# A change to a kernel

A Trainium2 kernel in Tile for eight cores. Each change is traced through the code before it is run; then its result is given, and at the end why.

## The inputs

From the reference program:

~~~python
kernel_name = 'mk_xattn_ffn_d2_seqx_r8_e5055e'
~~~

The reference program's inputs, by name, type and shape, before any split over the cores:

~~~text
x: bfloat16 [32, 128, 128]
ctx_1024: bfloat16 [32, 128, 128]
L0_xattn_Wi_w: bfloat16 [8, 384]
L0_xattn_Wi_b: bfloat16 [8]
L0_xattn_Wf_w: bfloat16 [8, 384]
L0_xattn_Wf_b: bfloat16 [8]
L0_xattn_gn_w: bfloat16 [128]
L0_xattn_gn_b: bfloat16 [128]
L0_ffn_gate_w: bfloat16 [128, 8]
L0_ffn_w1: bfloat16 [8, 128, 512]
L0_ffn_w2: bfloat16 [8, 512, 128]
L1_xattn_w_q: bfloat16 [128, 1024]
L1_xattn_w_k: bfloat16 [128, 1024]
L1_xattn_w_v: bfloat16 [128, 1024]
L1_xattn_w_o: bfloat16 [1024, 128]
L1_ffn_Win: bfloat16 [128, 64]
L1_ffn_bin_: bfloat16 [64]
L1_ffn_W1: bfloat16 [64, 16]
L1_ffn_b1: bfloat16 [64, 16]
L1_ffn_W2: bfloat16 [64, 16]
L1_ffn_b2: bfloat16 [64]
L1_ffn_Wout: bfloat16 [64, 128]
L1_ffn_bout: bfloat16 [128]
~~~

## The kernel

This version passes the check below. Parts that the changes do not touch are left out, as marked.

~~~python
import concourse.bass as bass
import concourse.tile as tile
from concourse import mybir
A = mybir.AluOpType
AF = mybir.ActivationFunctionType
AX = mybir.AxisListType
F32 = mybir.dt.float32
BF = mybir.dt.bfloat16
FH = mybir.dt.float16
I32 = mybir.dt.int32
PSUM = bass.MemoryType.PSUM
def input_shard_spec():
    cores = ("core_a", "core_b", "hbm")
    return {"x": (cores, None, None), "ctx_1024": (cores, None, None)}
class Ps:
    def __init__(self, dt=F32):
        self.dt = dt
        self.t = None
    def __getitem__(self, k):
        return self.t[k] if self.dt == F32 else self.t[:].bitcast(self.dt)[k]
class Order:
    HOP, PEN, LOOK, MARGIN, FEED = 0.17, 0.2, 0.9, 2.0, 4200
    SAME = {"PE": 0.0, "DVE": 0.07, "ACT": 0.1, "POOL": 0.1}
    def __init__(self, nbanks):
        self.ops, self.nbanks = [], nbanks
        self.bias = 0.0
        self.feed = None
    def op(self, alts, r=(), w=(), after=0.0):
        self.ops.append(dict(alts=alts, r=list(r), w=list(w), bias=self.bias, after=after, i=len(self.ops)))
    def issue(self, banks):
        ops = self.ops
        lastw, readers = {}, {}
# ... lines 33 to 65 left out
        while todo:
# ... lines 67 to 131 left out
            for k in need:
                b = min((b for b in range(self.nbanks) if bank_free[b] <= t), key=lambda b: bank_free[b])
                bank_free[b] = 1e9
                hold[k] = b
                k.t = banks[b]
            end = t + alt[1]
            free[e] = end
            done[i], eng_of[i] = end, e
            for k in o["ps"]:
                users[k] -= 1
                if not users[k]:
                    bank_free[hold[k]] = end + self.HOP
            for x in o["succ"]:
                left[x] -= 1
            todo.discard(i)
            if e == "PE":
                fed.append((t, alt[1] / 0.00052))
            alt[2]()
        return max(done.values())
def kernel(tc, ins, outs):
    nc = tc.nc
    out = outs[0]
    V, S, G, T = nc.vector, nc.scalar, nc.gpsimd, nc.tensor
    NB = 4
    EPS = 1e-5
    with (
        tc.sbuf_pool(name="const", bufs=1) as cp,
        tc.psum_pool(name="ps", bufs=1) as pp,
    ):
        banks = [pp.tile([128, 512], F32, name=f"bank{k}") for k in range(8)]
        ctr = [0]
        def sb(shape, dt, name="t"):
            ctr[0] += 1
            return cp.tile(shape, dt, name=f"{name}_{ctr[0]}")
        ctx = cp.tile([128, NB, 128], BF, name="ctx")
        xs = cp.tile([128, NB, 128], BF, name="xs")
        wg = cp.tile([16, 384], BF, name="wg")
        gb = cp.tile([128, 2], BF, name="gb")
        gnw = cp.tile([128, 128], BF, name="gnw")
        gnb = cp.tile([128, 128], BF, name="gnb")
        wk = cp.tile([128, 1024], BF, name="wk")
        wv = cp.tile([128, 1024], BF, name="wv")
        wq = cp.tile([128, 1024], BF, name="wq")
        wo = cp.tile([128, 8, 128], BF, name="wo")
        wgate = cp.tile([128, 8], BF, name="wgate")
        w1 = [cp.tile([128, 2, 512], BF, name=f"w1_{e}") for e in range(4)]
        w2 = [cp.tile([128, 2, 4, 128], BF, name=f"w2_{e}") for e in range(4)]
        win = cp.tile([128, 64], BF, name="win")
        wout2 = cp.tile([128, 128], BF, name="wout2")
        b2col = cp.tile([128, 1], BF, name="b2col")
        w1b = cp.tile([128, 64, 16], BF, name="w1b")
        fcol = cp.tile([128, 3, 8], BF, name="fcol")
        bincol = cp.tile([128, 1], BF, name="bincol")
        boutb = cp.tile([128, 128], BF, name="boutb")
        dma = nc.sync.dma_start
        dma(out=xs[:], in_=ins["x"].rearrange("b s d -> s b d"))
        nc.scalar.dma_start(out=ctx[:], in_=ins["ctx_1024"].rearrange("b s d -> s b d"))
# ... lines 189 to 213 left out
        Q = Order(7)
        def pe(n, cols, fn, r=(), w=(), after=0.0):
            Q.op([("PE", n * max(0.036, cols * 0.00052), fn)], r, w, after)
        def dve(dur, fn, r=(), w=(), after=0.0):
            Q.op([("DVE", dur, fn)], r, w, after)
        def act(dur, fn, r=(), w=(), after=0.0):
            Q.op([("ACT", dur, fn)], r, w, after)
        def pool(dur, fn, r=(), w=(), after=0.0):
            Q.op([("POOL", dur, fn)], r, w, after)
        def either(alts, r=(), w=(), after=0.0):
            Q.op(alts, r, w, after)
        def evac(n, out_, in_, r, w, after=0.0):
            either([("ACT", 0.06 + 0.00083 * n, lambda: S.copy(out=out_(), in_=in_())), ("DVE", 0.07 + 0.00104 * n, lambda: V.tensor_copy(out=out_(), in_=in_()))], r, w, after)
        S.preload_act_table_set("natural_log_exp_and_others")
# ... lines 228 to 231 left out
        identf = sb([128, 128], F32, "identf")
        identb = sb([128, 128], BF, "identb")
# ... lines 234 to 240 left out
        pool(0.23, lambda: G.tensor_copy(out=identb[:], in_=identf[:]), ["identf"], ["identb"])
        pool(0.23, lambda: G.tensor_copy(out=identh[:], in_=identf[:]), ["identf"], ["identh"])
# ... lines 243 to 245 left out
        warm = sb([128, 128], BF, "warm")
        V.memset(warm[:], 1.0)
        Q.feed = lambda: T.matmul(out=banks[7][:, 0:128], lhsT=warm[:], rhs=warm[:], start=True, stop=True)
        def ln(src, b, nb, dst, rk, wk_, after=0.0):
            st = sb([128, nb, 6], F32, "st")
            mv = sb([128, nb, 2], F32, "mv")
# ... lines 252 to 259 left out
            def norm(E, i):
                E.tensor_scalar(out=dst[:, i, :], in0=src[:, b + i, :], scalar1=mv[:, i, 0:1], scalar2=rs[:, i : i + 1], op0=A.subtract, op1=A.mult)
# ... lines 262 to 266 left out
        def ctx_tr():
            for b in range(NB):
                T.transpose(out=pt0[:, b * 128 : (b + 1) * 128], in_=ctx[:, b, :], identity=identb[:])
# ... lines 270 to 280 left out
        def wg_tr():
            for k in range(3):
                T.transpose(out=pw[:, k * 16 : (k + 1) * 16], in_=wg[:, k * 128 : (k + 1) * 128], identity=identb[0:16, 0:16])
# ... lines 284 to 295 left out
        def gates():
            for b in range(NB):
                for g in range(2):
                    o = pgv()[32 * b : 32 * b + 32, g, :]
                    bs = slice(b * 128, (b + 1) * 128)
                    T.matmul(out=o, lhsT=wgc[:, g, :, :], rhs=ctxT[:, bs], start=True, stop=False, tile_position=(0, 32 * b))
                    T.matmul(out=o, lhsT=wgq[:, g, :, :], rhs=qEO[:, 0, bs], start=False, stop=False, tile_position=(0, 32 * b))
                    T.matmul(out=o, lhsT=wgq[:, g, :, :], rhs=qEO[:, 1, bs], start=False, stop=True, tile_position=(0, 32 * b))
        pe(24, 32, gates, ["wgc", "wgq", "qE", "qO", "ctxT"], [pg])
        absf, minf, cs, av, Mx = [sb([128, 128], F32, n) for n in ("absf", "minf", "cs", "av", "Mx")]
# ... lines 306 to 308 left out
        act(0.16, lambda: S.activation(out=absf[:], in_=absf[:], func=AF.Exp, scale=-1.0), ["abs"], ["abs2"])
        act(0.16, lambda: S.activation(out=absf[:], in_=absf[:], func=AF.Ln, bias=1.0, scale=1.0), ["abs2"], ["abs3"])
        dve(0.26, lambda: V.tensor_scalar(out=minf[:], in0=pgv()[:, 1, :], scalar1=gbf[:, 1:2], scalar2=0.0, op0=A.add, op1=A.min), [pg, "gbf"], ["minf"])
        dve(0.32, lambda: V.tensor_tensor_scan(out=cs[:], data0=minf[:], data1=absf[:], initial=0.0, op0=A.add, op1=A.subtract), ["minf", "abs3"], ["cs"])
        dve(0.26, lambda: V.scalar_tensor_tensor(out=av[:], in0=pgv()[:, 0, :], scalar=gbf[:, 0:1], in1=cs[:], op0=A.add, op1=A.subtract), [pg, "cs", "gbf"], ["av"])
        dve(0.32, lambda: V.tensor_tensor_scan(out=Mx[:], data0=av[:], data1=av[:], initial=-3.0e38, op0=A.max, op1=A.max), ["av"], ["Mx"])
        dve(0.2, lambda: V.scalar_tensor_tensor(out=T3[:, 2, :], in0=cs[:], scalar=-1.0, in1=Mx[:], op0=A.mult, op1=A.subtract), ["cs", "Mx"], [("T3", 2)])
        dve(0.13, lambda: V.tensor_scalar(out=rsum[:], in0=Mx[:, 127:128], scalar1=Mx[:, 0:1], scalar2=0.5, op0=A.add, op1=A.mult), ["Mx"], ["rsum"])
        dve(0.2, lambda: V.tensor_scalar(out=T3[:, 0, :], in0=av[:], scalar1=rsum[:], scalar2=None, op0=A.subtract), ["av", "rsum"], [("T3", 0)])
        dve(0.2, lambda: V.tensor_scalar(out=T3[:, 1, :], in0=Mx[:], scalar1=rsum[:], scalar2=-1.0, op0=A.subtract, op1=A.mult), ["Mx", "rsum"], [("T3", 1)])
        p3 = Ps()
        for k in (2, 0, 1):
            pe(1, 512, lambda k=k: T.transpose(out=p3[:, k * 128 : (k + 1) * 128], in_=T3[:, k, :], identity=identf[:]), [("T3", k)], [p3])
        wez = sb([128, 3, NB, 8], F32, "wez")
        act(0.13, lambda: S.activation(out=wez[:], in_=p3[:, 0:384].rearrange("p (k b r h) -> p k b r h", k=3, b=4, r=4)[:, :, :, 0, :], func=AF.Exp), [p3], ["wez"])
        zv1 = sb([128, NB, 8], F32, "zv1")
        pool(0.15, lambda: G.tensor_scalar(out=zv1[:], in0=wez[:, 2, :, :], scalar1=1.0, scalar2=1e-6, op0=A.mult, op1=A.add), ["wez"], ["zv1"])
        hm = sb([128, 32], F32, "hm")
        ctxc = sb([128, 32, 16], F32, "ctxc")
        ctxv = ctx[:].rearrange("p b (h e) -> p (b h) e", h=8)
        dve(0.6, lambda: V.reduce_sum(out=hm[:], in_=ctxv, axis=AX.X), [], ["hm"], 2.9)
        dve(0.6, lambda: V.scalar_tensor_tensor(out=ctxc[:], in0=hm[:].unsqueeze(2).broadcast_to([128, 32, 16]), scalar=-1.0 / 16, in1=ctxv, op0=A.mult, op1=A.add), ["hm"], ["ctxc"])
        vw = sb([128, 32, 17], BF, "vw")
        wv_ = wez[:, 0, :, :].rearrange("p b h -> p (b h)")
        xb = sb([128, NB, 128], F32, "xb")
        pool(1.1, lambda: G.tensor_tensor(out=xb[:], in0=xs[:], in1=gnb[:].unsqueeze(1).broadcast_to([128, NB, 128]), op=A.add), [], ["xb"], 6.6)
        x1 = sb([128, NB, 128], F32, "x1")
        def l0attn(b0, nb):
            k0 = 8 * b0
            nk = 8 * nb
            C = sb([128, 4, nb, 2, 128], FH, "C")
            for gg in range(2):
                bts = [Ps(), Ps()]
                def sc(gg=gg, bts=bts):
                    for bb in range(nb):
                        for u in range(2):
                            g = 2 * gg + u
                            ps = slice(32 * g, 32 * g + 32)
                            bs = slice((b0 + bb) * 128, (b0 + bb + 1) * 128)
                            T.matmul(out=bts[u][:, bb * 256 : (bb + 1) * 256].rearrange("p (e i) -> p e i", e=2), lhsT=ctxT[ps, bs], rhs=qEO[ps, :, bs], start=True, stop=True, tile_position=(32 * g, 0))
                pe(nb, 256, sc, ["ctxT", "qE", "qO"], bts)
                for u in range(2):
                    g = 2 * gg + u
                    Cv = C[:, g, :, :, :].rearrange("p b e i -> p (b e) i")
                    evac(256 * nb, lambda Cv=Cv: Cv.rearrange("p k i -> p (k i)"), lambda bt=bts[u]: bt[:, 0 : 256 * nb], [bts[u]], [("C", b0, g)])
                    pool(0.05 + 0.27 * nb, lambda Cv=Cv: G.affine_select(out=Cv, in_=Cv, pattern=[[0, 2 * nb], [1, 128]], compare_op=A.is_ge, fill=0.0, base=0, channel_multiplier=-1), [("C", b0, g)], [("Cm", b0, g)])
            vs = slice(k0, k0 + nk)
            dve(0.07 + 0.133 * nb, lambda: V.tensor_tensor(out=vw[:, vs, 0:16], in0=ctxc[:, vs, :], in1=wv_[:, vs].unsqueeze(2).broadcast_to([128, nk, 16]), op=A.mult), ["ctxc", "wez"], [("vw", b0)])
            pool(0.13, lambda: G.tensor_copy(out=vw[:, vs, 16], in_=wv_[:, vs]), ["wez"], [("vw1", b0)])
            ph = Ps()
            phv = lambda: ph[:, 0 : 17 * nk].rearrange("p (k e) -> p k e", e=17)
            for h2 in range(4):
                def pv(h2=h2):
                    for bb in range(nb):
                        for e in range(2):
                            h = 2 * h2 + e
                            T.matmul(out=phv()[:, bb * 8 + h, :], lhsT=C[:, h2, bb, e, :], rhs=vw[:, (b0 + bb) * 8 + h, :], start=True, stop=True)
                pe(2 * nb, 128, pv, [("Cm", b0, h2), ("vw", b0), ("vw1", b0)], [ph])
            Hs = sb([128, nk, 17], F32, "Hs")
            sq = sb([128, nk, 16], F32, "sq")
            sm = sb([128, 6, nk], F32, "smt")
            Hg = sb([128, nb, 8, 16], F32, "Hg")
            ho = sb([128, nk, 16], F32, "ho")
            ev = wez[:, 1, b0 : b0 + nb, :].rearrange("p b h -> p (b h)")
            zv = zv1[:, b0 : b0 + nb, :].rearrange("p b h -> p (b h)")
            u = object()
            K = lambda n: (u, n)
            dve(0.07 + 0.0177 * nk / 2 * 2, lambda: V.tensor_tensor(out=Hs[:], in0=phv(), in1=ev.unsqueeze(2).broadcast_to([128, nk, 17]), op=A.mult), [ph, "wez"], [K("Hs")])
            act(0.06 + 0.0135 * nk, lambda: S.activation(out=sq[:], in_=Hs[:, :, 0:16], func=AF.Square), [K("Hs")], [K("sq")])
            pool(0.1 + 0.033 * nk, lambda: G.tensor_tensor(out=Hg[:], in0=Hs[:, :, 0:16].rearrange("p (b h) e -> p b h e", b=nb), in1=gnw[:].rearrange("p (h e) -> p h e", h=8).unsqueeze(1).broadcast_to([128, nb, 8, 16]), op=A.mult), [K("Hs")], [K("Hg")])
            dve(0.09, lambda: V.scalar_tensor_tensor(out=sm[:, 0, :], in0=Hs[:, :, 16], scalar=-1.0, in1=Hs[:, :, 16], op0=A.mult, op1=A.max), [K("Hs")], [K(0)])
            dve(0.09, lambda: V.scalar_tensor_tensor(out=sm[:, 0, :], in0=sm[:, 0, :], scalar=1e-6, in1=zv, op0=A.add, op1=A.max), [K(0), "zv1"], [K(1)])
            dve(0.17, lambda: V.reciprocal(out=sm[:, 1, :], in_=sm[:, 0, :]), [K(1)], [K(2)])
            dve(0.09, lambda: V.tensor_tensor(out=sm[:, 3, :], in0=sm[:, 1, :], in1=sm[:, 1, :], op=A.mult), [K(2)], [K(3)])
            dve(0.07 + 0.017 * nk, lambda: V.reduce_sum(out=sm[:, 2, :], in_=sq[:], axis=AX.X), [K("sq")], [K(4)])
            dve(0.09, lambda: V.tensor_tensor(out=sm[:, 3, :], in0=sm[:, 2, :], in1=sm[:, 3, :], op=A.mult), [K(3), K(4)], [K(5)])
            act(0.2, lambda: S.activation(out=sm[:, 4, :], in_=sm[:, 3, :], func=AF.Ln, bias=epsc[:], scale=1.0 / 16), [K(5)], [K(6)])
            act(0.11, lambda: S.activation(out=sm[:, 4, :], in_=sm[:, 4, :], func=AF.Exp, scale=-0.5), [K(6)], [K(7)])
            dve(0.09, lambda: V.tensor_tensor(out=sm[:, 5, :], in0=sm[:, 4, :], in1=sm[:, 1, :], op=A.mult), [K(7), K(2)], [K(8)])
            dve(0.07 + 0.017 * nk, lambda: V.tensor_tensor(out=ho[:], in0=Hg[:].rearrange("p b h e -> p (b h) e"), in1=sm[:, 5, :].unsqueeze(2).broadcast_to([128, nk, 16]), op=A.mult), [K(8), K("Hg")], [K("ho")])
            hov = ho[:].rearrange("p (b h) e -> p b (h e)", b=nb)
            bsl = slice(b0, b0 + nb)
            dve(0.07 + 0.017 * nk, lambda: V.tensor_tensor(out=x1[:, bsl, :], in0=hov, in1=xb[:, bsl, :], op=A.add), [K("ho"), "xb"], [("x1", b0 + i) for i in range(nb)])
        kT = sb([128, 8, 512], BF, "kT")
        Vx = sb([128, NB, 16, 65], BF, "Vx")
        pool(0.28, lambda: G.memset(Vx[:, :, :, 64:65], 1.0), [], ["Vx1"])
        def kproj(p):
            bt = Ps()
            pe(1, 512, lambda: T.matmul(out=bt[:], lhsT=wk[:, p * 128 : (p + 1) * 128], rhs=ctxT[:], start=True, stop=True), ["ctxT"], [bt], 8.0)
            evac(512, lambda: kT[:, p, :], lambda: bt[:], [bt], [("kT", p)])
        def vproj(b, u):
            bt = Ps()
            pe(1, 512, lambda: T.matmul(out=bt[:], lhsT=ctxT[:, b * 128 : (b + 1) * 128], rhs=wv[:, u * 512 : (u + 1) * 512], start=True, stop=True), ["ctxT"], [bt], 9.0)
            evac(512, lambda: Vx[:, b, 8 * u : 8 * u + 8, 0:64], lambda: bt[:].rearrange("p (h e) -> p h e", h=8), [bt], [("Vx", b, u)])
        x2 = sb([128, NB, 128], F32, "x2")
        def lnT(src, b0, nb, nm):
            n = sb([128, nb, 128], FH, "n" + nm)
            nT = sb([128, nb * 128], FH, "nT" + nm)
            u = object()
            ln(src, b0, nb, n, lambda i: (nm, b0 + i), lambda i: (u, i))
            pt = Ps(FH)
            for i in range(nb):
                pe(1, 128, lambda i=i: T.transpose(out=pt[:, i * 128 : (i + 1) * 128], in_=n[:, i, :], identity=identh[:]), [(u, i)], [pt])
            either([("DVE", 0.07 + 0.067 * nb, lambda: V.tensor_copy(out=nT[:], in_=pt[:, 0 : nb * 128])), ("ACT", 0.06 + 0.107 * nb, lambda: S.copy(out=nT[:], in_=pt[:, 0 : nb * 128]))], [pt], [(u, "T")])
            return nT, (u, "T")
        def ffn0(b0, nb):
            nT, kN = lnT(x1, b0, nb, "x1")
            u = object()
            K = lambda *n: (u,) + n
            W = nb * 128
            EC = 4 // nb
# ... lines 420 to 424 left out
            def logits():
                for i in range(nb):
                    T.matmul(out=pl[:, i * 8 : (i + 1) * 8], lhsT=nT[:, i * 128 : (i + 1) * 128], rhs=wgate[:], start=True, stop=True)
# ... lines 428 to 439 left out
            for e in range(8):
                h = sb([128, 4, W], BF, "h")
                for c2 in range(nb):
                    bt = Ps()
                    cn = 4 // nb
                    def up(e=e, c2=c2, bt=bt, cn=cn):
                        for k in range(cn):
                            c = cn * c2 + k
                            T.matmul(out=bt[:, k * W : (k + 1) * W], lhsT=w1[e // 2][:, e % 2, c * 128 : (c + 1) * 128], rhs=nT[:], start=True, stop=True)
# ... lines 449 to 451 left out
                if e % EC == 0:
                    py = Ps()
                pyv = lambda py=py: py[:].rearrange("p (e b d) -> p e b d", e=EC, b=nb)
                def down(e=e, h=h, pyv=pyv):
                    for i in range(nb):
                        for c in range(4):
                            T.matmul(out=pyv()[:, e % EC, i, :], lhsT=h[:, c, i * 128 : (i + 1) * 128], rhs=w2[e // 2][:, e % 2, c, :], start=(c == 0), stop=(c == 3))
                pe(4 * nb, 128, down, [K("h", e, c2) for c2 in range(nb)], [py], 9.9 + 0.75 * e)
                if e % EC == EC - 1:
                    q = e // EC
                    ty = sb([128, EC, nb, 128], BF, "ty")
                    dve(0.6, lambda ty=ty, pyv=pyv, q=q: V.tensor_tensor(out=ty[:], in0=pyv(), in1=cmb[:, :, EC * q : EC * q + EC].rearrange("p b e -> p e b").unsqueeze(3).broadcast_to([128, EC, nb, 128]), op=A.mult), [py] + [K("cmb", i) for i in range(nb)], [K("ty", q)])
                    tys[q] = ty
            pz = Ps()
            nq = 8 // EC
            def comb(q):
                for k in range(EC):
                    T.matmul(out=pz[:, 0:W], lhsT=identb[:], rhs=tys[q][:, k, :, :].rearrange("p b d -> p (b d)"), start=(q == 0 and k == 0), stop=(q == nq - 1 and k == EC - 1))
            def comb0():
                for q in range(nq - 1):
                    comb(q)
            pe(8 - EC, W, comb0, [K("ty", q) for q in range(nq - 1)], [pz])
            pe(EC, W, lambda: comb(nq - 1), [K("ty", nq - 1)], [pz])
            for i in range(nb):
                dve(0.27, lambda i=i: V.scalar_tensor_tensor(out=x2[:, b0 + i, :], in0=pz[:, i * 128 : (i + 1) * 128], scalar=gs[:, i, 1:2], in1=x1[:, b0 + i, :], op0=A.mult, op1=A.add), [pz, K("rc", i), ("x1", b0 + i)], [("x2", b0 + i)])
        x3 = sb([128, NB, 128], F32, "x3")
        rl = sb([128, NB, 16], F32, "rl")
        def l1attn(b0, nb):
            nT, kN = lnT(x2, b0, nb, "x2")
            u = object()
            K = lambda *n: (u,) + n
            W = nb * 128
            qT = sb([128, 8, W], BF, "qT")
            PB = 4 // nb
            for t in range(2 * nb):
                bt = Ps()
                def qp(t=t, bt=bt):
                    for k in range(PB):
                        p = PB * t + k
                        T.matmul(out=bt[:, k * W : (k + 1) * W], lhsT=wq[:, p * 128 : (p + 1) * 128], rhs=nT[:], start=True, stop=True)
                pe(PB, W, qp, [kN], [bt], 16.0)
                qv = qT[:, PB * t : PB * t + PB, :].rearrange("p u t -> p (u t)")
                either([("ACT", 0.48, lambda qv=qv, bt=bt: S.mul(out=qv, in_=bt[:], mul=0.125)), ("DVE", 0.6, lambda qv=qv, bt=bt: V.tensor_scalar(out=qv, in0=bt[:], scalar1=0.125, scalar2=None, op0=A.mult))], [bt], [K("q", p) for p in range(PB * t, PB * t + PB)])
            for i in range(nb):
                b = b0 + i
                bs = slice(b * 128, (b + 1) * 128)
                Os = sb([128, 8, 2, 64], BF, "Os")
                for t in range(2):
                    PT = sb([128, 2, 4, 128], BF, "PT")
                    bts = [Ps(), Ps()]
                    def sc(t=t, bts=bts, bs=bs, i=i):
                        for k in range(4):
                            for e in range(2):
                                ps = slice(64 * e, 64 * e + 64)
                                T.matmul(out=bts[e][:, k * 128 : (k + 1) * 128], lhsT=kT[ps, 4 * t + k, bs], rhs=qT[ps, 4 * t + k, i * 128 : (i + 1) * 128], start=True, stop=True, tile_position=(64 * e, 0))
                    pe(4, 128, sc, [("kT", p) for p in range(4 * t, 4 * t + 4)] + [K("q", p) for p in range(4 * t, 4 * t + 4)], bts)
                    for e in range(2):
                        act(0.48, lambda PT=PT, e=e, bt=bts[e]: S.activation(out=PT[:, e, :, :].rearrange("p u i -> p (u i)"), in_=bt[:], func=AF.Exp), [bts[e]], [K("PT", i, t, e)])
                        bo = Ps()
                        bov = lambda bo=bo: bo[:, 0:260].rearrange("p (u c) -> p u c", u=4)
                        def pvm(t=t, e=e, b=b, PT=PT, bov=bov):
                            for k in range(4):
                                T.matmul(out=bov()[:, k, :], lhsT=PT[:, e, k, :], rhs=Vx[:, b, 2 * (4 * t + k) + e, :], start=True, stop=True)
                        pe(4, 65, pvm, [K("PT", i, t, e), ("Vx", b, t), "Vx1"], [bo])
                        rlv = rl[:, b, 8 * t + 4 * e : 8 * t + 4 * e + 4]
                        dve(0.1, lambda rlv=rlv, bov=bov: V.reciprocal(out=rlv, in_=bov()[:, :, 64]), [bo], [("rl", b, t, e)])
                        dve(0.34, lambda rlv=rlv, bov=bov, Os=Os, t=t, e=e: V.tensor_tensor(out=Os[:, 4 * t : 4 * t + 4, e, :], in0=bov()[:, :, 0:64], in1=rlv.unsqueeze(2).broadcast_to([128, 4, 64]), op=A.mult), [bo, ("rl", b, t, e)], [K("Os", i, t, e)])
                OT = sb([128, 8, 128], BF, "OT")
                pw_ = Ps()
                for t in range(2):
                    po = Ps(BF)
                    def ot(t=t, po=po, Os=Os):
                        for k in range(4):
                            T.transpose(out=po[:, k * 128 : (k + 1) * 128], in_=Os[:, 4 * t + k, :, :].rearrange("p e c -> p (e c)"), identity=identb[:])
                    pe(4, 128, ot, [K("Os", i, t, 0), K("Os", i, t, 1)], [po])
                    ov = lambda OT=OT, t=t: OT[:, 4 * t : 4 * t + 4, :].rearrange("p u i -> p (u i)")
                    either([("DVE", 0.34, lambda ov=ov, po=po: V.tensor_copy(out=ov(), in_=po[:, 0:512])), ("ACT", 0.48, lambda ov=ov, po=po: S.copy(out=ov(), in_=po[:, 0:512]))], [po], [K("OT", i, t)])
                for t in range(2):
                    def wom(OT=OT, pw_=pw_, t=t):
                        for p in range(4 * t, 4 * t + 4):
                            T.matmul(out=pw_[:, 0:128], lhsT=OT[:, p, :], rhs=wo[:, p, :], start=(p == 0), stop=(p == 7))
                    pe(4, 128, wom, [K("OT", i, t)], [pw_])
                dve(0.2, lambda b=b, pw_=pw_: V.tensor_tensor(out=x3[:, b, :], in0=pw_[:, 0:128], in1=x2[:, b, :], op=A.add), [pw_, ("x2", b)], [("x3", b)])
        winE = sb([128, 8, 2, 64], BF, "winE")
        binf = sb([128, 1], F32, "binf")
# ... lines 537 to 543 left out
        def consts():
            LT = 20.0
            perm = lambda t: t[:].rearrange("p m (u c) -> p c u m", u=2)
            pool(0.14, lambda: G.tensor_copy(out=bf_[:], in_=fcol[:]), [], ["bf_"], LT)
            pool(0.12, lambda: G.tensor_copy(out=binf[:], in_=bincol[:]), [], ["binf"], LT)
            pool(0.16, lambda: G.tensor_scalar(out=bE[:], in0=bf_[:, 0, :], scalar1=binf[:], scalar2=None, op0=A.mult), ["bf_", "binf"], ["bE"])
            pool(0.14, lambda: G.tensor_tensor(out=bEb[:], in0=bE[:], in1=bf_[:, 1, :], op=A.add), ["bE", "bf_"], ["bEb"])
            pool(0.16, lambda: G.tensor_scalar(out=nbE[:], in0=bEb[:], scalar1=-1.0, scalar2=0.0, op0=A.mult, op1=A.add), ["bEb"], ["nbE"])
            for k in range(8):
                pool(0.46, lambda k=k: G.tensor_tensor(out=winE[:, k, :, :], in0=win[:].unsqueeze(1).broadcast_to([128, 2, 64]), in1=perm(w1b)[:, k, :, :], op=A.mult), [], ["winE"], LT)
            pool(1.85, lambda: G.tensor_tensor(out=w2e[:], in0=wout2[:].unsqueeze(1).broadcast_to([128, 8, 128]), in1=bf_[:, 2, :].unsqueeze(2).broadcast_to([128, 8, 128]), op=A.mult), ["bf_"], ["w2e"], LT)
            pr = Ps()
            pc = Ps()
            def row():
                for k in range(8):
                    T.matmul(out=pr[0:1, 0:128], lhsT=bEb[:, k : k + 1], rhs=w2e[:, k, :], start=(k == 0), stop=False)
                T.matmul(out=pr[0:1, 0:128], lhsT=b2col[0:64, :], rhs=wout2[0:64, :], start=False, stop=True)
            pe(9, 128, row, ["bEb", "w2e"], [pr], LT)
            act(0.17, lambda: S.copy(out=crow[:], in_=pr[0:1, 0:128]), [pr], ["crow"])
            pe(1, 512, lambda: T.matmul(out=pc[:, 0:128], lhsT=ones[0:1, :], rhs=crow[:], start=True, stop=True), ["crow"], [pc])
            dve(0.2, lambda: V.tensor_tensor(out=fcst[:], in0=pc[:, 0:128], in1=boutb[:], op=A.add), [pc], ["fcst"])
        mine = sb([128, NB, 128], BF, "mine")
        def ffn1(b0, nb):
            nT, kN = lnT(x3, b0, nb, "x3")
            bsl = slice(b0, b0 + nb)
            w = nb * 128
            u = object()
            K = lambda *n: (u,) + n
            xc = sb([128, nb, 128], F32, "xc")
            pool(0.1 + 0.31 * nb, lambda: G.tensor_tensor(out=xc[:], in0=x3[:, bsl, :], in1=fcst[:].unsqueeze(1).broadcast_to([128, nb, 128]), op=A.add), ["fcst"] + [("x3", b0 + i) for i in range(nb)], [K("xc")])
            hh = sb([128, 8, w], BF, "hh")
            pf = Ps()
            cn = 4 // nb
            for t in range(2 * nb):
                bt = Ps()
                def up(t=t, bt=bt):
                    for k in range(cn):
                        c = t * cn + k
                        T.matmul(out=bt[:, k * w : (k + 1) * w], lhsT=winE[:, c, :, :].rearrange("p u m -> p (u m)"), rhs=nT[:], start=True, stop=True)
                pe(4, 128, up, [kN, "winE"], [bt])
                cl = slice(t * cn, (t + 1) * cn)
                dve(0.6, lambda cl=cl, bt=bt: V.tensor_tensor(out=hh[:, cl, :], in0=bt[:].rearrange("p (c t) -> p c t", c=cn), in1=nbE[:, cl].unsqueeze(2).broadcast_to([128, cn, w]), op=A.max), [bt, "nbE"], [K("hh", t)])
            def fin():
                for bb in range(nb):
                    for c in range(8):
                        T.matmul(out=pf[:, bb * 128 : (bb + 1) * 128], lhsT=hh[:, c, bb * 128 : (bb + 1) * 128], rhs=w2e[:, c, :], start=(c == 0), stop=(c == 7))
            pe(8 * nb, 128, fin, [K("hh", t) for t in range(2 * nb)] + ["w2e"], [pf])
            dve(0.07 + 0.133 * nb, lambda: V.tensor_tensor(out=mine[:, bsl, :], in0=pf[:, 0:w].rearrange("p (b d) -> p b d", b=nb), in1=xc[:], op=A.add), [pf, K("xc")], [("mine", b0)])
        every = sb([128, 8 * 512], BF, "every")
        outv = out.rearrange("(r b) s d -> s r b d", r=8)
        pieces = [(0, 1), (1, 1), (2, 1), (3, 1)]
        with tc.collective(replica_groups=[list(range(8))], shared_outs=[every[:]], sems=len(pieces)) as cc:
            def slot(k):
                b, nb = pieces[k]
                return every[:, b * 1024 : (b + nb) * 1024].rearrange("p (r f) -> p r f", r=8)
            def send(k):
                b, nb = pieces[k]
                cc.remote_dma_broadcast_einops(slot(k), mine[:, b : b + nb, :].rearrange("p b d -> p (b d)"), remote_sem=cc.sems[k], repeat="R p f -> S p R f")
            def recv(k):
                b, nb = pieces[k]
                cc.wait_inc(cc.sems[k], 16, acquire=[slot(k)])
                for bb in range(nb):
                    nc.sync.dma_start(out=outv[:, :, b + bb, :], in_=slot(k)[:, :, bb * 128 : (bb + 1) * 128])
            def stage(bias):
                Q.bias = bias
            stage(0.0)
            for b, nb in [(0, 1), (1, 1), (2, 1), (3, 1)]:
                stage(-2.0 * b)
                l0attn(b, nb)
            stage(-30.0)
            for p in range(8):
                kproj(p)
            for b in range(NB):
                for u in range(2):
                    vproj(b, u)
            consts()
            for b, nb in [(0, 1), (1, 1), (2, 1), (3, 1)]:
                stage(-2.0 * b)
                ffn0(b, nb)
            for b, nb in [(0, 2), (2, 2)]:
                stage(-2.0 * b)
                l1attn(b, nb)
            for b, nb in [(0, 1), (1, 1), (2, 1), (3, 1)]:
                stage(-2.0 * b)
                ffn1(b, nb)
            for k, (b, nb) in enumerate(pieces):
                stage(-2.0 * b)
                pool(0.5, lambda k=k: send(k), [("mine", b + i) for i in range(nb)], [("sent", k)])
            ET = mybir.EngineType
            with tc.manual_schedule(engines={ET.PE, ET.DVE, ET.Activation, ET.Pool}):
                print("est", Q.issue(banks))
            for k in range(len(pieces)):
                recv(k)
~~~

## The check

Each version is built for the chip and then run in the instruction-level simulator with its race detector on. The run must end, and the outputs must be finite and agree with the reference within bounds. A version can fail by a data race, a semaphore race, a deadlock, NaN or inf, wrong values, a read of memory that it has not written, or a refusal by the build. The simulator fills memory that was never written with NaN and refuses most reads of bytes that still belong to an earlier tile. Tile gives a tile its slot at its first write; tiles of one tag take their slots in the order in which the code first writes them, while other ready work may be reordered; a deadlock over slots is found when the kernel is built.

## Change 1, to the kernel above

~~~diff
--- before.py
+++ after.py
@@ -159,10 +159,14 @@
         tc.psum_pool(name="ps", bufs=1) as pp,
     ):
         banks = [pp.tile([128, 512], F32, name=f"bank{k}") for k in range(8)]
-        ctr = [0]
+        ctr, made, used = [0], {}, {}
         def sb(shape, dt, name="t"):
-            ctr[0] += 1
-            return cp.tile(shape, dt, name=f"{name}_{ctr[0]}")
+            key = (tuple(shape), str(dt), name)
+            k = used[key] = used.get(key, 0) + 1
+            if k > len(made.setdefault(key, [])):
+                ctr[0] += 1
+                made[key].append(cp.tile(shape, dt, name=f"{name}_{ctr[0]}"))
+            return made[key][k - 1]
         ctx = cp.tile([128, NB, 128], BF, name="ctx")
         xs = cp.tile([128, NB, 128], BF, name="xs")
         wg = cp.tile([16, 384], BF, name="wg")
@@ -333,7 +337,7 @@
         xb = sb([128, NB, 128], F32, "xb")
         pool(1.1, lambda: G.tensor_tensor(out=xb[:], in0=xs[:], in1=gnb[:].unsqueeze(1).broadcast_to([128, NB, 128]), op=A.add), [], ["xb"], 6.6)
         x1 = sb([128, NB, 128], F32, "x1")
-        def l0attn(b0, nb):
+        def l0attn(b0, nb, safe=False):
             k0 = 8 * b0
             nk = 8 * nb
             C = sb([128, 4, nb, 2, 128], FH, "C")
@@ -350,11 +354,32 @@
                 for u in range(2):
                     g = 2 * gg + u
                     Cv = C[:, g, :, :, :].rearrange("p b e i -> p (b e) i")
-                    evac(256 * nb, lambda Cv=Cv: Cv.rearrange("p k i -> p (k i)"), lambda bt=bts[u]: bt[:, 0 : 256 * nb], [bts[u]], [("C", b0, g)])
+                    flat = lambda Cv=Cv: Cv.rearrange("p k i -> p (k i)")
+                    if safe:
+                        ex = Ps()
+                        E = sb([128, 512], F32, "E")
+                        def expo(ex=ex, g=g):
+                            for bb in range(nb):
+                                for e in range(2):
+                                    p = 32 * (b0 + bb) + 2 * g + e
+                                    row = identf[:, p : p + 1].broadcast_to([128, 128])
+                                    o = ex[:, (2 * bb + e) * 128 : (2 * bb + e + 1) * 128]
+                                    T.matmul(out=o, lhsT=row, rhs=nMx[:], start=True, stop=False)
+                                    T.matmul(out=o, lhsT=av[:], rhs=row, start=False, stop=True)
+                        pe(16, 128, expo, ["nMx"], [ex])
+                        dve(0.6, lambda ex=ex, E=E: V.tensor_scalar(out=E[:, 0 : 256 * nb], in0=ex[:, 0 : 256 * nb], scalar1=0.0, scalar2=None, op0=A.min), [ex], [("E", b0, g)])
+                        act(0.5, lambda E=E: S.activation(out=E[:, 0 : 256 * nb], in_=E[:, 0 : 256 * nb], func=AF.Exp), [("E", b0, g)], [("E2", b0, g)])
+                        dve(0.6, lambda flat=flat, E=E, bt=bts[u]: V.tensor_tensor(out=flat(), in0=bt[:, 0 : 256 * nb], in1=E[:, 0 : 256 * nb], op=A.mult), [bts[u], ("E2", b0, g)], [("C", b0, g)])
+                    else:
+                        evac(256 * nb, flat, lambda bt=bts[u]: bt[:, 0 : 256 * nb], [bts[u]], [("C", b0, g)])
                     pool(0.05 + 0.27 * nb, lambda Cv=Cv: G.affine_select(out=Cv, in_=Cv, pattern=[[0, 2 * nb], [1, 128]], compare_op=A.is_ge, fill=0.0, base=0, channel_multiplier=-1), [("C", b0, g)], [("Cm", b0, g)])
             vs = slice(k0, k0 + nk)
-            dve(0.07 + 0.133 * nb, lambda: V.tensor_tensor(out=vw[:, vs, 0:16], in0=ctxc[:, vs, :], in1=wv_[:, vs].unsqueeze(2).broadcast_to([128, nk, 16]), op=A.mult), ["ctxc", "wez"], [("vw", b0)])
-            pool(0.13, lambda: G.tensor_copy(out=vw[:, vs, 16], in_=wv_[:, vs]), ["wez"], [("vw1", b0)])
+            if safe:
+                dve(0.3, lambda: V.tensor_copy(out=vw[:, vs, 0:16], in_=ctxc[:, vs, :]), ["ctxc"], [("vw", b0)])
+                pool(0.13, lambda: G.memset(vw[:, vs, 16:17], 1.0), [], [("vw1", b0)])
+            else:
+                dve(0.07 + 0.133 * nb, lambda: V.tensor_tensor(out=vw[:, vs, 0:16], in0=ctxc[:, vs, :], in1=wv_[:, vs].unsqueeze(2).broadcast_to([128, nk, 16]), op=A.mult), ["ctxc", "wez"], [("vw", b0)])
+                pool(0.13, lambda: G.tensor_copy(out=vw[:, vs, 16], in_=wv_[:, vs]), ["wez"], [("vw1", b0)])
             ph = Ps()
             phv = lambda: ph[:, 0 : 17 * nk].rearrange("p (k e) -> p k e", e=17)
             for h2 in range(4):
@@ -373,7 +398,10 @@
             zv = zv1[:, b0 : b0 + nb, :].rearrange("p b h -> p (b h)")
             u = object()
             K = lambda n: (u, n)
-            dve(0.07 + 0.0177 * nk / 2 * 2, lambda: V.tensor_tensor(out=Hs[:], in0=phv(), in1=ev.unsqueeze(2).broadcast_to([128, nk, 17]), op=A.mult), [ph, "wez"], [K("Hs")])
+            if safe:
+                dve(0.35, lambda: V.tensor_copy(out=Hs[:], in_=phv()), [ph], [K("Hs")])
+            else:
+                dve(0.07 + 0.0177 * nk / 2 * 2, lambda: V.tensor_tensor(out=Hs[:], in0=phv(), in1=ev.unsqueeze(2).broadcast_to([128, nk, 17]), op=A.mult), [ph, "wez"], [K("Hs")])
             act(0.06 + 0.0135 * nk, lambda: S.activation(out=sq[:], in_=Hs[:, :, 0:16], func=AF.Square), [K("Hs")], [K("sq")])
             pool(0.1 + 0.033 * nk, lambda: G.tensor_tensor(out=Hg[:], in0=Hs[:, :, 0:16].rearrange("p (b h) e -> p b h e", b=nb), in1=gnw[:].rearrange("p (h e) -> p h e", h=8).unsqueeze(1).broadcast_to([128, nb, 8, 16]), op=A.mult), [K("Hs")], [K("Hg")])
             dve(0.09, lambda: V.scalar_tensor_tensor(out=sm[:, 0, :], in0=Hs[:, :, 16], scalar=-1.0, in1=Hs[:, :, 16], op0=A.mult, op1=A.max), [K("Hs")], [K(0)])
@@ -476,7 +504,7 @@
                 dve(0.27, lambda i=i: V.scalar_tensor_tensor(out=x2[:, b0 + i, :], in0=pz[:, i * 128 : (i + 1) * 128], scalar=gs[:, i, 1:2], in1=x1[:, b0 + i, :], op0=A.mult, op1=A.add), [pz, K("rc", i), ("x1", b0 + i)], [("x2", b0 + i)])
         x3 = sb([128, NB, 128], F32, "x3")
         rl = sb([128, NB, 16], F32, "rl")
-        def l1attn(b0, nb):
+        def l1attn(b0, nb, safe=False):
             nT, kN = lnT(x2, b0, nb, "x2")
             u = object()
             K = lambda *n: (u,) + n
@@ -504,9 +532,32 @@
                             for e in range(2):
                                 ps = slice(64 * e, 64 * e + 64)
                                 T.matmul(out=bts[e][:, k * 128 : (k + 1) * 128], lhsT=kT[ps, 4 * t + k, bs], rhs=qT[ps, 4 * t + k, i * 128 : (i + 1) * 128], start=True, stop=True, tile_position=(64 * e, 0))
-                    pe(4, 128, sc, [("kT", p) for p in range(4 * t, 4 * t + 4)] + [K("q", p) for p in range(4 * t, 4 * t + 4)], bts)
+                    rk_ = [("kT", p) for p in range(4 * t, 4 * t + 4)] + [K("q", p) for p in range(4 * t, 4 * t + 4)]
+                    if not safe:
+                        pe(4, 128, sc, rk_, bts)
                     for e in range(2):
-                        act(0.48, lambda PT=PT, e=e, bt=bts[e]: S.activation(out=PT[:, e, :, :].rearrange("p u i -> p (u i)"), in_=bt[:], func=AF.Exp), [bts[e]], [K("PT", i, t, e)])
+                        if safe:
+                            bt = Ps()
+                            pT = Ps(BF)
+                            nm = sb([128, 4], F32, "nm")
+                            P = sb([128, 4, 128], BF, "P")
+                            def scq(t=t, e=e, bt=bt, bs=bs, i=i):
+                                ps = slice(64 * e, 64 * e + 64)
+                                for k in range(4):
+                                    T.matmul(out=bt[:, k * 128 : (k + 1) * 128], lhsT=qT[ps, 4 * t + k, i * 128 : (i + 1) * 128], rhs=kT[ps, 4 * t + k, bs], start=True, stop=True, tile_position=(64 * e, 0))
+                            def ptr(P=P, pT=pT):
+                                for k in range(4):
+                                    T.transpose(out=pT[:, k * 128 : (k + 1) * 128], in_=P[:, k, :], identity=identb[:])
+                            w_ = object()
+                            pe(4, 128, scq, rk_, [bt])
+                            dve(0.6, lambda bt=bt, nm=nm: V.tensor_reduce(out=nm[:], in_=bt[:].rearrange("p (k j) -> p k j", k=4), op=A.max, axis=AX.X), [bt], [(w_, "m")])
+                            dve(0.08, lambda nm=nm: V.tensor_scalar(out=nm[:], in0=nm[:], scalar1=-1.0, scalar2=None, op0=A.mult), [(w_, "m")], [(w_, "n")])
+                            for k in range(4):
+                                act(0.26, lambda bt=bt, nm=nm, P=P, k=k: S.activation(out=P[:, k, :], in_=bt[:, k * 128 : (k + 1) * 128], func=AF.Exp, bias=nm[:, k : k + 1], scale=1.0), [bt, (w_, "n")], [(w_, "P", k)])
+                            pe(4, 128, ptr, [(w_, "P", k) for k in range(4)], [pT])
+                            dve(0.34, lambda PT=PT, e=e, pT=pT: V.tensor_copy(out=PT[:, e, :, :].rearrange("p u i -> p (u i)"), in_=pT[:, 0:512]), [pT], [K("PT", i, t, e)])
+                        else:
+                            act(0.48, lambda PT=PT, e=e, bt=bts[e]: S.activation(out=PT[:, e, :, :].rearrange("p u i -> p (u i)"), in_=bt[:], func=AF.Exp), [bts[e]], [K("PT", i, t, e)])
                         bo = Ps()
                         bov = lambda bo=bo: bo[:, 0:260].rearrange("p (u c) -> p u c", u=4)
                         def pvm(t=t, e=e, b=b, PT=PT, bov=bov):
@@ -562,7 +613,8 @@
             act(0.17, lambda: S.copy(out=crow[:], in_=pr[0:1, 0:128]), [pr], ["crow"])
             pe(1, 512, lambda: T.matmul(out=pc[:, 0:128], lhsT=ones[0:1, :], rhs=crow[:], start=True, stop=True), ["crow"], [pc])
             dve(0.2, lambda: V.tensor_tensor(out=fcst[:], in0=pc[:, 0:128], in1=boutb[:], op=A.add), [pc], ["fcst"])
-        mine = sb([128, NB, 128], BF, "mine")
+        mine = sb([128, NB * 128 + 2], BF, "mine")
+        mineb = mine[:, 0 : NB * 128].rearrange("p (b d) -> p b d", b=NB)
         def ffn1(b0, nb):
             nT, kN = lnT(x3, b0, nb, "x3")
             bsl = slice(b0, b0 + nb)
@@ -588,17 +640,39 @@
                     for c in range(8):
                         T.matmul(out=pf[:, bb * 128 : (bb + 1) * 128], lhsT=hh[:, c, bb * 128 : (bb + 1) * 128], rhs=w2e[:, c, :], start=(c == 0), stop=(c == 7))
             pe(8 * nb, 128, fin, [K("hh", t) for t in range(2 * nb)] + ["w2e"], [pf])
-            dve(0.07 + 0.133 * nb, lambda: V.tensor_tensor(out=mine[:, bsl, :], in0=pf[:, 0:w].rearrange("p (b d) -> p b d", b=nb), in1=xc[:], op=A.add), [pf, K("xc")], [("mine", b0)])
-        every = sb([128, 8 * 512], BF, "every")
+            dve(0.07 + 0.133 * nb, lambda: V.tensor_tensor(out=mineb[:, bsl, :], in0=pf[:, 0:w].rearrange("p (b d) -> p b d", b=nb), in1=xc[:], op=A.add), [pf, K("xc")], [("mine", b0)])
+        def verdict():
+            okr = sb([128, 1], F32, "okr")
+            rc = sb([128, NB * 16], F32, "rc")
+            okl = sb([128, 1], F32, "okl")
+            okb = sb([128, 1], BF, "okb")
+            rlf = rl[:].rearrange("p b h -> p (b h)")
+            dve(0.08, lambda: V.tensor_tensor(out=okr[:], in0=Mx[:, 127:128], in1=Mx[:, 0:1], op=A.subtract), ["Mx"], ["rng"])
+            dve(0.08, lambda: V.tensor_scalar(out=okr[:], in0=okr[:], scalar1=140.0, scalar2=None, op0=A.is_le), ["rng"], ["okr"])
+            rk = [("rl", b, t, e) for b in range(NB) for t in range(2) for e in range(2)]
+            pool(0.3, lambda: G.tensor_scalar(out=rc[:], in0=rlf, scalar1=1.0e-30, scalar2=1.0e30, op0=A.max, op1=A.min), rk, ["rc"])
+            pool(0.3, lambda: G.tensor_tensor(out=rc[:], in0=rc[:], in1=rlf, op=A.is_equal), ["rc"], ["rc2"])
+            dve(0.13, lambda: V.tensor_reduce(out=okl[:], in_=rc[:], op=A.min, axis=AX.X), ["rc2"], ["okl"])
+            dve(0.08, lambda: V.tensor_tensor(out=okb[:], in0=okl[:], in1=okr[:], op=A.mult), ["okl", "okr"], ["okb"])
+            pk = Ps()
+            pe(1, 128, lambda: T.matmul(out=pk[:, 0:1], lhsT=warm[:], rhs=okb[:], start=True, stop=True), ["okb"], [pk])
+            dve(0.1, lambda: V.tensor_scalar(out=mine[:, NB * 128 : NB * 128 + 2], in0=pk[:, 0:1].broadcast_to([128, 2]), scalar1=127.5, scalar2=None, op0=A.is_ge), [pk], ["flag"])
+        every = sb([128, 8 * (NB * 128 + 2)], BF, "every")
+        every2 = sb([128, 8, NB * 128], BF, "every2")
         outv = out.rearrange("(r b) s d -> s r b d", r=8)
         pieces = [(0, 1), (1, 1), (2, 1), (3, 1)]
-        with tc.collective(replica_groups=[list(range(8))], shared_outs=[every[:]], sems=len(pieces)) as cc:
+        NP = len(pieces)
+        with tc.collective(replica_groups=[list(range(8))], shared_outs=[every[:], every2[:]], sems=2 * NP + 2) as cc:
+            done_inc = nc.gpsimd.remote_dma_broadcast_local_sem_inc
+            def span(k):
+                b, nb = pieces[k]
+                return b * 128, (b + nb) * 128 + (2 if k == NP - 1 else 0)
             def slot(k):
-                b, nb = pieces[k]
-                return every[:, b * 1024 : (b + nb) * 1024].rearrange("p (r f) -> p r f", r=8)
+                lo, hi = span(k)
+                return every[:, 8 * lo : 8 * hi].rearrange("p (r f) -> p r f", r=8)
             def send(k):
-                b, nb = pieces[k]
-                cc.remote_dma_broadcast_einops(slot(k), mine[:, b : b + nb, :].rearrange("p b d -> p (b d)"), remote_sem=cc.sems[k], repeat="R p f -> S p R f")
+                lo, hi = span(k)
+                cc.remote_dma_broadcast_einops(slot(k), mine[:, lo:hi], remote_sem=cc.sems[k], local_sem=cc.sems[NP + k], repeat="R p f -> S p R f")
             def recv(k):
                 b, nb = pieces[k]
                 cc.wait_inc(cc.sems[k], 16, acquire=[slot(k)])
@@ -607,7 +681,7 @@
             def stage(bias):
                 Q.bias = bias
             stage(0.0)
-            for b, nb in [(0, 1), (1, 1), (2, 1), (3, 1)]:
+            for b, nb in [(0, 2), (2, 2)]:
                 stage(-2.0 * b)
                 l0attn(b, nb)
             stage(-30.0)
@@ -620,17 +694,46 @@
             for b, nb in [(0, 1), (1, 1), (2, 1), (3, 1)]:
                 stage(-2.0 * b)
                 ffn0(b, nb)
-            for b, nb in [(0, 2), (2, 2)]:
+            for b, nb in [(0, 1), (1, 1), (2, 1), (3, 1)]:
                 stage(-2.0 * b)
                 l1attn(b, nb)
             for b, nb in [(0, 1), (1, 1), (2, 1), (3, 1)]:
                 stage(-2.0 * b)
                 ffn1(b, nb)
+            stage(-2.0 * 3)
+            verdict()
             for k, (b, nb) in enumerate(pieces):
                 stage(-2.0 * b)
-                pool(0.5, lambda k=k: send(k), [("mine", b + i) for i in range(nb)], [("sent", k)])
+                pool(0.5, lambda k=k: send(k), [("mine", b + i) for i in range(nb)] + (["flag"] if k == NP - 1 else []), [("sent", k)])
             ET = mybir.EngineType
             with tc.manual_schedule(engines={ET.PE, ET.DVE, ET.Activation, ET.Pool}):
-                print("est", Q.issue(banks))
-            for k in range(len(pieces)):
+                Q.issue(banks)
+            for k in range(NP):
                 recv(k)
+            fl = sb([1, 1], F32, "fl")
+            fi = sb([1, 1], I32, "fi")
+            V.tensor_reduce(out=fl[:], in_=slot(NP - 1)[0:1, :, span(NP - 1)[1] - span(NP - 1)[0] - 1], op=A.min, axis=AX.X)
+            V.tensor_scalar(out=fi[:], in0=fl[:], scalar1=0.5, scalar2=None, op0=A.is_ge)
+            fv = nc.values_load(fi[:], min_val=0, max_val=1)
+            for k in range(NP):
+                lo, hi = span(k)
+                cc.wait_inc(cc.sems[NP + k], done_inc, acquire_for_writing=[mine[:, lo:hi]], block_collective=True)
+            with tc.If(fv == 0, preferred_fallthrough_block=False):
+                Q = Order(7)
+                used.clear()
+                nMx = sb([128, 128], F32, "nMx")
+                dve(0.2, lambda: V.tensor_scalar(out=nMx[:], in0=Mx[:], scalar1=-1.0, scalar2=None, op0=A.mult), [], ["nMx"])
+                for b, nb in [(0, 2), (2, 2)]:
+                    l0attn(b, nb, safe=True)
+                for b, nb in [(0, 1), (1, 1), (2, 1), (3, 1)]:
+                    ffn0(b, nb)
+                for b, nb in [(0, 1), (1, 1), (2, 1), (3, 1)]:
+                    l1attn(b, nb, safe=True)
+                for b, nb in [(0, 1), (1, 1), (2, 1), (3, 1)]:
+                    ffn1(b, nb)
+                Q.issue(banks)
+                cc.remote_dma_broadcast_einops(every2[:], mine[:, 0 : NB * 128], remote_sem=cc.sems[2 * NP], local_sem=cc.sems[2 * NP + 1], repeat="R p f -> S p R f")
+                cc.wait_inc(cc.sems[2 * NP], 16, acquire=[every2[:]])
+                cc.wait_inc(cc.sems[2 * NP + 1], done_inc, acquire_for_writing=[mine[:, 0 : NB * 128]], block_collective=True)
+                for b in range(NB):
+                    nc.sync.dma_start(out=outv[:, :, b, :], in_=every2[:, :, b * 128 : (b + 1) * 128])
~~~

### Trace

1. The diff, in its order.
   - `sb` now caches tiles by (shape, dtype, name). `used` counts requests and `made` stores tiles.
   - `l0attn(safe)` adds PSUM `ex`, SBUF `E`, two fp32 matmuls per head, a clamp, an Exp and a multiply. It uses unweighted `vw` and copies `Hs`.
   - `l1attn(safe)` adds PSUM `bt` and `pT`, SBUF `nm` and `P`, a row maximum and transposes.
   - `mine` becomes 514 columns, with view `mineb`. `verdict` writes the flag in columns 512:514.
   - `every` becomes 8*514 columns, and `every2` is new. Semaphores go from 4 to 10, with local semaphores at 4..7 and a fallback pair at 8 and 9.
   - Grouping changes to `l0attn` (0,2),(2,2) and `l1attn` one batch at a time.
   - The tail reads the flag, waits for the local sends, and under `tc.If(fv == 0)` recomputes everything and sends again.

2. Cache on the first pass. For the first `h`, `used` becomes 1 and `made` is empty, so a tile is made. For the 17th, `used` is 17 and `made` holds 16, so another is made. For the 32nd likewise. Does the cache save space on this pass? No: `used` is never decremented, so every request gets its own tile with its own name, in a `bufs=1` pool.

3. Cache after `used.clear()`. The fallback's first `h` gets `made[key][0]`, and its 32nd gets the 32nd tile, so old keys cost nothing more. `E`, `P`, `nm` and `nMx` are keys that the first pass never requests, because they occur only under `safe` or inside the `If`. The Python body of `tc.If` is traced whatever the runtime flag is, so these tiles must exist in the built kernel.

4. How many new ones? `l0attn(safe=True)` runs twice, with `gg` 0..1 and `u` 0..1: 2*4 = 8 tiles `E`, [128,512] F32, 2048 bytes per partition each, 16,384 together. `l1attn(safe=True)` runs for four batches, two `t` and two `e`: 16 tiles `P`, [128,4,128] BF, 1024 bytes each, 16,384 together. `nMx` is 512. That is 33,280 bytes before the small `nm` tiles. `every2` adds 8*512*2 = 8192. The growth is large, so a sum is needed.

5. Bytes per partition of the declared input tiles: `ctx`, `xs` 2048; `wg` 768; `gb` 32 padded; `gnw`, `gnb` 512; `wk`, `wv`, `wq`, `wo` 8192; `wgate` 32; `w1`, `w2` 8*2048 = 16,384; `win`, `wout2`, `b2col`, `w1b`, `fcol`, `bincol`, `boutb` 128+256+32+2048+64+32+256 = 2816. Total 30,784.

6. Printed single working tiles: `identf`, `identb`, `warm` 1024; five scan tiles 2560; `wez`, `zv1`, `hm` 640; `ctxc` 2048; `vw` 1088; `xb`, `x1`, `x2`, `x3` 8192; `kT` 8192; `Vx` 4*16*65*2 = 8320; `rl` 256; `winE` 2048; `binf` 32. Total 34,400. The declarations of `ctxT`, `qEO`, `T3`, `w2e` and `identh` are left out. They are not counted here.

7. Repeated tiles.
   - `l0attn`, two calls: `C` 4096, `Hs` 1088, `sq` 1024, `smt` 384, `Hg` 1024, `ho` 1024, which is 8640 each and 17,280 together.
   - `lnT`, twelve calls: `n` and `nT` 256 each, 6144.
   - `ffn0`: `h` 4*128*2 = 1024, times 8 experts and 4 calls, 32,768; `ty` 1024*2*4 = 8192. Together 40,960.
   - `l1attn`: `qT` 2048*4 = 8192; `Os` 8192; `OT` 8192; `PT` 2048*8 = 16,384. Together 40,960.
   - `ffn1`: `xc` 2048, `hh` 8192, together 10,240.
   - `mine` 1056 padded, `every` 8224, `every2` 8192, verdict's `rc` 256: 17,728.

8. The sum without fallback-only tiles is 30,784 + 34,400 + 17,280 + 6144 + 40,960 + 40,960 + 10,240 + 17,728 = 198,496. With `E`, `P` and `nMx`: 198,496 + 33,280 = 231,776. The Trainium skill's page on SBUF gives 224 KiB physical per partition, 229,376 bytes, and about 208 KiB, 212,992 bytes, after the descriptor scratch. The printed tiles alone pass both.

9. Does the same count contradict the passing version? There `every` is 8192, `mine` 1024, and `every2`, `rc`, `E`, `P`, `nMx` are absent. Its four one-batch `l0attn` calls hold 4*4320 = 17,280, the same. The wider `l1attn` calls give the same sums for `qT`, `Os`, `PT` and `OT`. Thus 198,496 - 8192 - 256 - 32 - 32 = 189,984, which leaves about 23,000 bytes for the unprinted tiles. The method agrees with a fitting kernel, and the added roughly 41,800 bytes do not fit in that remainder.

10. Could `E` or `P` share a slot? The name is `E_{ctr}` with `ctr` raised at each creation, so each has its own tag. `used.clear()` runs only once, before both `l0attn` calls, so no `E` is handed out twice. No sharing arises.

11. Remaining places, briefly. `Q = Order(7)` rebinds the variable that `pe`, `dve` and the others close over in the same function, so fallback operations enter the new list. `ex` groups are closed pairs over disjoint 128-column ranges, in order on TensorE, so a later `start=True` clears bits of finished groups only. `nMx` is written before `expo` through the "nMx" dependency. The flag reads `slot(3)` column 129, where `span(3)` is (384, 514), so width 130; `verdict` writes 512:514 before `send(3)` through "flag". Local semaphores 4..7 are each waited on before the fallback writes `mine`. GpSimd operations in `verdict` touch only SBUF. The body of `issue` is partly left out.

12. The SBUF excess is certain on every schedule and is met while the kernel is built, before any simulated instruction. No ordering fault was found ahead of it. The forecast is that the build refuses the kernel for lack of SBUF space, chiefly because the eight `E` and sixteen `P` tiles are all distinct on top of `every2`.

Verdict before the run: the build refuses it (chance of passing: 9 in 100).

### Result

The version was refused by the build.

~~~text
AssertionError: tensor_tensor on nc.gpsimd: is_equal with in0 dt.float32, in1 dt.float32 and out dt.float32 has no Pool-engine datapath: with a floating-point out the Pool engine runs only pow, or add, subtract and mult on floating-point inputs (neuron-cc: NCC_IBIR766 "the Pool engine only supports pow/add/subtract/mult for float TensorTensor", or NCC_IXCG966 / NCC_IXCG083 when in0 is a 32- or 64-bit integer); use nc.vector.tensor_tensor
~~~

## Trying a fix

The message names a `tensor_tensor` on `nc.gpsimd` with `is_equal` and float32 for `in0`, `in1` and `out`. With a float output the Pool engine runs only `pow`, or `add`, `subtract` and `mult` on float inputs. Only one line fits: the one in `verdict` that change 1 added, `pool(0.3, lambda: G.tensor_tensor(out=rc[:], in0=rc[:], in1=rlf, op=A.is_equal), ["rc"], ["rc2"])`. `rc` is F32 and `rlf` is a view of the F32 tile `rl`. The clamp into `rc` comes first by the key "rc" and is a `tensor_scalar`, which the message does not concern. The other printed `G.tensor_tensor` calls use `add` or `mult`. A repair can make the same comparison on an engine that has it. The Vector engine does, the message names it, and it already runs the next operation on `rc`.

~~~diff
--- before.py
+++ after.py
@@ -652,5 +652,5 @@
             rk = [("rl", b, t, e) for b in range(NB) for t in range(2) for e in range(2)]
             pool(0.3, lambda: G.tensor_scalar(out=rc[:], in0=rlf, scalar1=1.0e-30, scalar2=1.0e30, op0=A.max, op1=A.min), rk, ["rc"])
-            pool(0.3, lambda: G.tensor_tensor(out=rc[:], in0=rc[:], in1=rlf, op=A.is_equal), ["rc"], ["rc2"])
+            dve(0.13, lambda: V.tensor_tensor(out=rc[:], in0=rc[:], in1=rlf, op=A.is_equal), ["rc"], ["rc2"])
             dve(0.13, lambda: V.tensor_reduce(out=okl[:], in_=rc[:], op=A.min, axis=AX.X), ["rc2"], ["okl"])
             dve(0.08, lambda: V.tensor_tensor(out=okb[:], in0=okl[:], in1=okr[:], op=A.mult), ["okl", "okr"], ["okb"])
~~~

The comparison keeps its operands, its result and its keys "rc" and "rc2", so `okl` still follows it, and no Pool comparison between tensors remains. The patch adds no tile. It does let the build go further, where the space counted in steps 4 to 8 of the trace may show: 231,776 bytes per partition against about 212,800 usable. The code after `Q.issue(banks)` is also unproven. Both weigh heavily against a pass at this try. Chance of passing: 22 in 100.

The patched version was refused by the build.

~~~text
ValueError: Not enough space for pool "const" with 238.78125 kb per partition, max_allocated=0 in MemoryType.SB. There was 207.8740234375 kb per partition left
Pool allocated at kernel.py:158
~~~

### A second try, on top of the first

The first fault is gone, and the space excess it hid now shows, the one step 8 of the trace found. Pool "const" needs 238.78125 kb where 207.8740234375 kb are left, so 30.907 kb must go. The step's printed sum, 231,776 bytes, is 226.3 kb; the rest is likely in left-out declarations. Change 1 adds eight `E` of 2 kb and sixteen `P` of 1 kb, 32 kb, all distinct because `used.clear()` runs once. Keeping one of each would save only 29 kb. `E` can vanish: the clamp stays in `ex`, and the exponential goes straight into its slice of `C`. `P` has the shape and dtype of `h`, whose tiles the first pass already made. Since `Order` follows keys and not tiles, a separate `Q.issue` per call keeps such reuse in order.

~~~diff
--- before.py
+++ after.py
@@ -358,5 +358,4 @@
                     if safe:
                         ex = Ps()
-                        E = sb([128, 512], F32, "E")
                         def expo(ex=ex, g=g):
                             for bb in range(nb):
@@ -368,7 +367,7 @@
                                     T.matmul(out=o, lhsT=av[:], rhs=row, start=False, stop=True)
                         pe(16, 128, expo, ["nMx"], [ex])
-                        dve(0.6, lambda ex=ex, E=E: V.tensor_scalar(out=E[:, 0 : 256 * nb], in0=ex[:, 0 : 256 * nb], scalar1=0.0, scalar2=None, op0=A.min), [ex], [("E", b0, g)])
-                        act(0.5, lambda E=E: S.activation(out=E[:, 0 : 256 * nb], in_=E[:, 0 : 256 * nb], func=AF.Exp), [("E", b0, g)], [("E2", b0, g)])
-                        dve(0.6, lambda flat=flat, E=E, bt=bts[u]: V.tensor_tensor(out=flat(), in0=bt[:, 0 : 256 * nb], in1=E[:, 0 : 256 * nb], op=A.mult), [bts[u], ("E2", b0, g)], [("C", b0, g)])
+                        dve(0.6, lambda ex=ex: V.tensor_scalar(out=ex[:, 0 : 256 * nb], in0=ex[:, 0 : 256 * nb], scalar1=0.0, scalar2=None, op0=A.min), [ex], [("E", b0, g)])
+                        act(0.5, lambda flat=flat, ex=ex: S.activation(out=flat(), in_=ex[:, 0 : 256 * nb], func=AF.Exp), [ex, ("E", b0, g)], [("E2", b0, g)])
+                        dve(0.6, lambda flat=flat, bt=bts[u]: V.tensor_tensor(out=flat(), in0=bt[:, 0 : 256 * nb], in1=flat(), op=A.mult), [bts[u], ("E2", b0, g)], [("C", b0, g)])
                     else:
                         evac(256 * nb, flat, lambda bt=bts[u]: bt[:, 0 : 256 * nb], [bts[u]], [("C", b0, g)])
@@ -541,5 +540,5 @@
                             pT = Ps(BF)
                             nm = sb([128, 4], F32, "nm")
-                            P = sb([128, 4, 128], BF, "P")
+                            P = sb([128, 4, 128], BF, "h")
                             def scq(t=t, e=e, bt=bt, bs=bs, i=i):
                                 ps = slice(64 * e, 64 * e + 64)
@@ -720,17 +719,15 @@
                 cc.wait_inc(cc.sems[NP + k], done_inc, acquire_for_writing=[mine[:, lo:hi]], block_collective=True)
             with tc.If(fv == 0, preferred_fallthrough_block=False):
-                Q = Order(7)
-                used.clear()
                 nMx = sb([128, 128], F32, "nMx")
-                dve(0.2, lambda: V.tensor_scalar(out=nMx[:], in0=Mx[:], scalar1=-1.0, scalar2=None, op0=A.mult), [], ["nMx"])
-                for b, nb in [(0, 2), (2, 2)]:
-                    l0attn(b, nb, safe=True)
-                for b, nb in [(0, 1), (1, 1), (2, 1), (3, 1)]:
-                    ffn0(b, nb)
-                for b, nb in [(0, 1), (1, 1), (2, 1), (3, 1)]:
-                    l1attn(b, nb, safe=True)
-                for b, nb in [(0, 1), (1, 1), (2, 1), (3, 1)]:
-                    ffn1(b, nb)
-                Q.issue(banks)
+                V.tensor_scalar(out=nMx[:], in0=Mx[:], scalar1=-1.0, scalar2=None, op0=A.mult)
+                steps = [(l0attn, b, 2, dict(safe=True)) for b in (0, 2)]
+                steps += [(ffn0, b, 1, {}) for b in range(NB)]
+                steps += [(l1attn, b, 1, dict(safe=True)) for b in range(NB)]
+                steps += [(ffn1, b, 1, {}) for b in range(NB)]
+                for fn, b, nb, kw in steps:
+                    Q = Order(7)
+                    used.clear()
+                    fn(b, nb, **kw)
+                    Q.issue(banks)
                 cc.remote_dma_broadcast_einops(every2[:], mine[:, 0 : NB * 128], remote_sem=cc.sems[2 * NP], local_sem=cc.sems[2 * NP + 1], repeat="R p f -> S p R f")
                 cc.wait_inc(cc.sems[2 * NP], 16, acquire=[every2[:]])
~~~

Without `E` and with `P` drawn from the tiles `h`, 32 kb go, and 238.78125 falls to 206.78125 kb, under 207.8740234375; reusing `nm` per call takes a little more. Results pass between calls only in `x1`, `x2`, `x3`, `rl` and `mine`, and Tile orders the reuse between issues. The new risks are fp16 rounding of the exponential, a left-out line of `issue` that needs a writer for each key, and faults in the tail that no run has reached. Chance of passing: 66 in 100.

The patched version passed the check.

The run confirms that the patched version builds and passes. Whether the input takes the arm under `tc.If(fv == 0)` is not shown, and the patched version was not run on a chip. The patch cures both refusals. It gives up `Order`'s interleaving of fallback calls and fp32 for the exponential. The try's "Results pass between calls only in" lists `rl`, yet each `l1attn` call reads only its own part. The try's "the rest is likely in left-out declarations" is a guess.

## Why change 1 failed

The first rule comes from the message: on Pool, what decides is the operation together with its dtypes. The printed Pool `tensor_tensor` calls of the passing version use only `add` and `mult`.

The second rule is about space. Each creation in `sb` has its own name in a `bufs=1` pool, so the pool needs the sum over all names. The passing version made no `E`, `P` or `every2`. `verdict` queues its lambdas for `Q.issue(banks)`, where the operation is refused; the pool total was reported only once that was mended.

On a chip. The build refuses this version, so no program exists and nothing reaches a chip.

The trace in hindsight. The forecast of a refusal by the build was right, but its cause was not the one met first. Step 12 is false in what it says this build meets: "The SBUF excess is certain on every schedule and is met while the kernel is built". The Pool `is_equal` stopped the build before the space was tested. Step 11 passed that line with "GpSimd operations in `verdict` touch only SBUF", which is true but tests the memory, not operation and dtype. Step 1 is also false in saying that the arm under `tc.If(fv == 0)` "recomputes everything": the arm calls only `l0attn`, `ffn0`, `l1attn` and `ffn1`, and uses `kT`, `Vx`, the gate results such as `av` and `Mx`, and what `consts` made as the first pass left them. The refusal does not turn on that.

The excess itself was real, as the first try's run shows. The pool asked for 244,512 bytes per partition, 12,736 more than the 231,776 of step 8, which leaves out small printed tiles such as `st`, `mv` and `nm` as well as the unprinted ones. The patched version lacks both faults: the comparison runs on the Vector engine, `E` is gone and `P` takes tiles of `h`. Of step 11's ordering points, the pass bears on the patched version, where `Q` is rebound for each call.

To carry over. When a change adds a `tensor_tensor` on GpSimd, check its operation together with its input and output dtypes, not only that its operands lie in SBUF: by the message, a floating-point output on Pool leaves only pow, or add, subtract and mult on floating-point inputs.
